# A change to a kernel

A Trainium2 kernel in raw Bass. Each change is traced through the code before it is run; then its result is given, and at the end why.

## The inputs

From the reference program:

~~~python
kernel_name = 'mk_adj_resnorm_d1_adj_r2_8bceb8'
_drawn_inputs = setup_inputs
def setup_inputs(seed: int=0):
    np.random.seed(seed)
    _w = jnp.asarray
    def _rec_inputs():
        import jax
        import jax.numpy as jnp
        _gk = jax.random.key(seed)
        x = -0.0004039 + 1 * jax.random.normal(jax.random.fold_in(_gk, 1), (32, 256, 384), jnp.float32)
        _a = jax.random.bernoulli(jax.random.fold_in(_gk, 2), 0.0625, (32, 256, 256))
        _af = _a.astype(jnp.float32)
        adj = _af
        return (x, adj)
    x, adj = _rec_inputs()
    def _L0_gnn_setup():
        import jax, jax.numpy as jnp
        import numpy as np
        B, S, H, L = (32, 256, 384, 2)
        def _layer_norm(z, a, b, eps=0.001):
            mu = jnp.mean(z, axis=-1, keepdims=True)
            sigma = jnp.std(z, axis=-1, keepdims=True, ddof=1)
            return (z - mu) / (sigma + eps) * a + b
        key = jax.random.key(seed)
        ks = jax.random.split(key, 6)
        hidden_state = jax.random.normal(ks[0], (B, S, H), dtype=jnp.float32)
        adjacency_matrix = (jax.random.uniform(ks[1], (B, S, S)) < 0.2).astype(jnp.float32)
        W_left = 0.05 * jax.random.normal(ks[2], (L, H, H), dtype=jnp.float32)
        W_right = 0.05 * jax.random.normal(ks[3], (L, H, H), dtype=jnp.float32)
        W_lin = 0.05 * jax.random.normal(ks[4], (L, H, H), dtype=jnp.float32)
        b_lin = jnp.zeros((L, H), dtype=jnp.float32)
        ln_a = jnp.ones((L, H), dtype=jnp.float32)
        ln_b = jnp.zeros((L, H), dtype=jnp.float32)
        return {'hidden_state': hidden_state, 'adjacency_matrix': adjacency_matrix, 'W_left': W_left, 'W_right': W_right, 'W_lin': W_lin, 'b_lin': b_lin, 'ln_a': ln_a, 'ln_b': ln_b}
    _L0_gnn_all = _L0_gnn_setup()
    _L0_gnn_in = {k: v for k, v in _L0_gnn_all.items() if k in ('W_left', 'W_right', 'W_lin', 'b_lin', 'ln_a', 'ln_b')}
    del _L0_gnn_all
    return {'x': x, 'adj': adj, 'L0_gnn_W_left': _L0_gnn_in['W_left'], 'L0_gnn_W_right': _L0_gnn_in['W_right'], 'L0_gnn_W_lin': _L0_gnn_in['W_lin'], 'L0_gnn_b_lin': _L0_gnn_in['b_lin'], 'L0_gnn_ln_a': _L0_gnn_in['ln_a'], 'L0_gnn_ln_b': _L0_gnn_in['ln_b']}
def setup_inputs(seed=0):
    import zlib
    import numpy as np
    out = dict(_drawn_inputs(seed))
    spreads = {'L0_gnn_b_lin': (0.0, 0.1), 'L0_gnn_ln_a': (1.0, 0.2), 'L0_gnn_ln_b': (0.0, 0.1)}
    factors = {}
    for name, (base, spread) in spreads.items():
        noise = np.random.default_rng([zlib.crc32(name.encode()), seed]).standard_normal(out[name].shape)
        drawn = base * np.exp(spread * noise) if base else spread * noise
        out[name] = jnp.asarray(drawn.astype(out[name].dtype))
    for name, factor in factors.items():
        out[name] = (out[name] * factor).astype(out[name].dtype)
    return out
~~~

## The kernel

This version passes the check below. Parts that the changes do not touch are left out, as marked.

~~~python
from contextlib import ExitStack
import concourse.bass as bass
from concourse import mybir
F32 = mybir.dt.float32
F32R = mybir.dt.float32r
ALU = mybir.AluOpType
ACT = mybir.ActivationFunctionType
P = 128
PAIR = 2
PHASES = 4
LN_EPS = 1e-3
SUM_EPS = 1e-10
OUT_EPS = 1e-5
PASSES = (("hi", "hi"), ("lo", "hi"), ("hi", "lo"))
class Slot:
    def __init__(self, pair, phase):
        self.pair, self.phase = pair, phase
        self.parity = phase % PAIR
        self.layer = phase // PAIR
        self.batch = pair * PAIR + self.parity
    @staticmethod
    def count(n):
        if isinstance(n, int):
            return max(n, 0)
        assert n.min_val > 0
        return n
    def shift(self, d):
        return Slot(self.pair + (self.phase + d) // PHASES, (self.phase + d) % PHASES)
    def done(self, per_slot, k):
        n = self.pair * (PHASES * per_slot) + (self.phase * per_slot + k)
        return self.count(n)
    def done_batch(self, per_batch, k):
        n = self.pair * (PAIR * per_batch) + (self.parity * per_batch + k)
        return self.count(n)
    def done_own(self, per, k):
        n = self.pair * per + k
        return self.count(n)
def build(nc, x, adj, w_left, w_right, w_lin, b_lin, ln_a, ln_b, out):
    B, S, H = x.shape
    L = w_left.shape[0]
    NS, NH = S // P, H // P
    assert S == 2 * P and H == 3 * P and L == 2 and B % PAIR == 0
    PAIRS = B // PAIR
    TEMPER = float(H) ** 0.5
    SCORES = 3 * P
    HL = H + 2
    DDOF = (H / (H - 1.0)) ** 0.5
    with ExitStack() as ctx:
        def sb(name, shape, dt=F32):
            return ctx.enter_context(nc.sbuf_tensor(name, shape, dt))
        def bank(name, shape):
            return ctx.enter_context(nc.psum_tensor(name, shape, F32))
        def sem(name):
            return ctx.enter_context(nc.semaphore(name))
        def parts(name, shape):
            return {"hi": sb(name + "_hi", shape, F32R), "lo": sb(name + "_lo", shape, F32R)}
        wr = parts("wr", [P, L, NH, H])
        wl = parts("wl", [P, L, NH, H])
        wt = parts("wt", [P, L, NH, H])
        w_stage = sb("w_stage", [P, 3, NH, H])
# ... lines 61 to 68 left out
        half = sb("half", [P, NS])
        neg_half = sb("neg_half", [P, NS])
        x_stage = sb("x_stage", [P, PAIR, NS, H])
        x_res = sb("x_res", [P, PAIR, NS, H])
        adj_stage = sb("adj_stage", [P, PAIR, NS, S])
# ... lines 74 to 98 left out
        out_shift = sb("out_shift", [P, PAIR, NS])
        proj = [bank(f"proj{c}", [P, 2 * S]) for c in range(NH)]
        score = [bank(f"score{j}", [P, 2 * S]) for j in range(NS)]
        ctx_ps = bank("ctx_ps", [P, NS, 2 * S])
        tr = bank("tr", [P, 2 * S])
        tr_bank = [tr[:, 0:S], ctx_ps[:, 0, 0:S], ctx_ps[:, 1, 0:S]]
        w_loaded = [[sem(f"w{l}{n}_loaded") for n in ("right", "left", "lin")] for l in range(L)]
        rows_loaded = sem("rows_loaded")
        x_loaded = [sem(f"x_loaded{p}") for p in range(PAIR)]
        adj_loaded = [sem(f"adj_loaded{p}") for p in range(PAIR)]
        x_copied = [sem(f"x_copied{p}") for p in range(PAIR)]
        stored = [sem(f"stored{p}") for p in range(PAIR)]
        consts_ready = sem("consts_ready")
        ident_filled = sem("ident_filled")
        ones_ready = sem("ones_ready")
        wt_done = sem("wt_done")
        w_hi_ready = sem("w_hi_ready")
        w_lo_ready = sem("w_lo_ready")
        transposed = sem("transposed")
        h_full_ready = sem("h_full_ready")
        ht_hi_ready = sem("ht_hi_ready")
        ht_lo_ready = sem("ht_lo_ready")
        g_done = sem("g_done")
        g_hi_ready = sem("g_hi_ready")
        g_lo_ready = sem("g_lo_ready")
        hl_done = sem("hl_done")
        hl_full_ready = sem("hl_full_ready")
# ... lines 126 to 128 left out
        masked_ready = sem("masked_ready")
        summed_ready = sem("summed_ready")
        exp_ready = sem("exp_ready")
        p_full_ready = sem("p_full_ready")
# ... lines 133 to 141 left out
        adj_done = sem("adj_done")
        adj_t_ready = sem("adj_t_ready")
# ... lines 144 to 148 left out
        out_stats_ready = sem("out_stats_ready")
# ... lines 150 to 153 left out
        out_ready = sem("out_ready")
        def element(dram, b):
            size = dram.shape[1] * dram.shape[2]
            flat = dram.rearrange("b s h -> (b s h)")[bass.ds(b * size, size)]
            return flat.rearrange("(n p h) -> p n h", p=P, h=dram.shape[2])
        def ahead(eng, dram, b, *counts):
            for value in (b * (dram.shape[1] * dram.shape[2] * 4), *counts):
                if not isinstance(value, int):
                    eng.to_reg(value)
        block = ctx.enter_context(nc.Block())
        def run_slots(eng, slot, first, last):
            first()
            for phase in (0, 1):
                slot(Slot(0, phase), at_start=(phase == 0), at_end=False)
            with eng.Fori(0, PAIRS - 1) as pair:
                for phase in (2, 3):
                    slot(Slot(pair, phase), at_start=False, at_end=False)
                for phase in (0, 1):
                    slot(Slot(pair + 1, phase), at_start=False, at_end=False)
            for phase in (2, 3):
                slot(Slot(PAIRS - 1, phase), at_start=False, at_end=(phase == 3))
            last()
        LAST = Slot(PAIRS - 1, PHASES - 1)
        @block.sync
        def _(sp):
            def load(b, parity):
                sp.dma_start(x_stage[:, parity], element(x, b)).then_inc(x_loaded[parity], 16)
                sp.dma_start(adj_stage[:, parity], element(adj, b)).then_inc(adj_loaded[parity], 16)
            def first():
                load(0, 0)
                for n, w in enumerate((w_right, w_left, w_lin)):
                    sp.dma_start(w_stage[:, n], w[0].rearrange("(k p) h -> p k h", p=P)).then_inc(w_loaded[0][n], 16)
                load(1, 1)
                sp.wait_ge(w_lo_ready, 5)
                for n, w in enumerate((w_right, w_left, w_lin)):
                    sp.dma_start(w_stage[:, n], w[1].rearrange("(k p) h -> p k h", p=P)).then_inc(w_loaded[1][n], 16)
            def store(s):
                ahead(sp, out, s.batch, s.done_batch(NS, NS))
                sp.wait_ge(out_ready, s.done_batch(NS, NS))
                sp.dma_start(element(out, s.batch), y[:, s.parity]).then_inc(stored[s.parity], 16)
            def put_by(s, more):
                p = s.parity
                if more:
                    ahead(sp, x, s.batch + PAIR, s.done_own(16, 0), s.done_own(16, 16), s.done(NH, NH),
                          s.done_batch(1, 1))
                    ahead(sp, adj, s.batch + PAIR)
                sp.wait_ge(x_loaded[p], s.done_own(16, 16))
                sp.wait_ge(stored[p], s.done_own(16, 0))
                sp.dma_start(x_res[:, p], x_stage[:, p]).then_inc(x_copied[p], 16)
                if more:
                    sp.wait_ge(x_copied[p], s.done_own(16, 16))
                    sp.wait_ge(transposed, s.done(NH, NH))
                    sp.wait_ge(mask_ready, s.done_batch(1, 1))
                    sp.dma_start(x_stage[:, p], element(x, s.batch + PAIR)).then_inc(x_loaded[p], 16)
                    sp.dma_start(adj_stage[:, p], element(adj, s.batch + PAIR)).then_inc(adj_loaded[p], 16)
            first()
            for phase in (0, 1):
                put_by(Slot(0, phase), True)
            with sp.Fori(0, PAIRS - 2) as pair:
                for phase in (0, 1):
                    store(Slot(pair, phase))
                    put_by(Slot(pair + 1, phase), True)
            for phase in (0, 1):
                store(Slot(PAIRS - 2, phase))
                put_by(Slot(PAIRS - 1, phase), False)
            for phase in (0, 1):
                store(Slot(PAIRS - 1, phase))
            for p in range(PAIR):
                sp.wait_ge(stored[p], 16 * PAIRS)
        @block.tensor
        def _(pe):
            def transpose_lin(l):
                pe.wait_ge(w_loaded[l][2], 16)
                for k in range(NH):
                    if l:
                        pe.wait_ge(hl_full_ready if k < NS else g_lo_ready, k + 1)
                    for o in range(NH):
                        last = nc.tensor.transpose(proj[k][:, o * P:(o + 1) * P],
                                                   w_stage[:, 2, o, k * P:(k + 1) * P], ident[:, :])
                    last.then_inc(wt_done, 1)
            def transpose_h(s):
                if s.layer == 0:
                    pe.wait_ge(x_loaded[s.parity], s.done_own(16, 16))
                    pe.wait_ge(centred_ready, s.done_batch(NS, -NS))
                    src = x_stage[:, s.parity]
                else:
                    pe.wait_ge(z_ready, s.done_batch(NS, NS))
                    src = z
                for k in range(NH):
                    if k == 0:
                        pe.wait_ge(ht_lo_ready, s.done(NH, 1 - NH))
                    for i in range(NS):
                        last = nc.tensor.transpose(tr_bank[k][:, i * P:(i + 1) * P],
                                                   src[:, i, k * P:(k + 1) * P], ident[:, :])
                    last.then_inc(transposed, 1)
            def project(s, c):
                if c < NS:
                    pe.wait_ge(hl_full_ready, s.done(NS, c + 1 - NS))
                for w, at in ((wr, 0), (wl, S)):
                    for k in range(NH):
                        for n, (a, b) in enumerate(PASSES):
                            if c == 0 and at == 0 and n == 0:
                                pe.wait_ge(ht_hi_ready, s.done(NH, k + 1))
                            if c == 0 and at == 0 and n == 2:
                                pe.wait_ge(ht_lo_ready, s.done(NH, k + 1))
                            last = nc.tensor.matmul(proj[c][:, at:at + S],
                                                    w[a][:, s.layer, k, c * P:(c + 1) * P],
                                                    ht[b][:, s.parity, k, :],
                                                    start=(k == 0 and n == 0), stop=(k == NH - 1 and n == 2))
                last.then_inc(g_done, 1)
            def linear(s, i):
                pe.wait_ge(g_lo_ready, s.done(NH, i + 1))
                for k in range(NH):
                    for n, (a, b) in enumerate(PASSES):
                        last = nc.tensor.matmul(proj[i][:, 0:H], ht[a][:, s.parity, k, i * P:(i + 1) * P],
                                                wt[b][:, s.layer, k, :],
                                                start=(k == 0 and n == 0), stop=(k == NH - 1 and n == 2))
                last.then_inc(hl_done, 1)
            def scores(s, j):
                if j == 0:
                    pe.wait_ge(g_lo_ready, s.done(NH, NH))
                    pe.wait_ge(adj_t_ready, s.done_batch(1, 1))
                pe.wait_ge(masked_ready, s.done(NS, j + 1 - NS))
                for k in range(NH):
                    for n, (a, b) in enumerate(PASSES):
                        last = nc.tensor.matmul(score[j][:, 0:SCORES], ht[a][:, s.parity, k, j * P:(j + 1) * P],
                                                g[b][:, k, j * P:j * P + SCORES],
                                                start=(k == 0 and n == 0), stop=(k == NH - 1 and n == 2))
                last.then_inc(score_done, 1)
            def context(s, i):
                if i == 0:
                    pe.wait_ge(p_lo_ready, s.done(NS, NS))
                    pe.wait_ge(hl_lo_ready, s.done(NS, NS))
                    if s is not LAST:
                        pe.wait_ge(ht_lo_ready, s.done(NH, 2 * NH))
                for j in range(NS):
                    q = i if j == 0 else 1 - i
                    for n, (a, b) in enumerate(PASSES):
                        wide = HL if b == "hi" else H
                        last = nc.tensor.matmul(ctx_ps[:, i, 0:wide], pt[a][:, j, q * P:(q + 1) * P],
                                                hl[b][:, s.parity, j, 0:wide],
                                                start=(j == 0 and n == 0), stop=(j == NS - 1 and n == 2))
                last.then_inc(ctx_done, 1)
            def transpose_adj(s):
                pe.wait_ge(adj_loaded[s.parity], s.done_own(16, 16))
                pe.wait_ge(masked_ready, s.done(NS, -NS - 1))
                for j in range(NS):
                    for n in range(NS):
                        i = n if j == 0 else 1 - n
                        last = nc.tensor.transpose(score[0][:, (2 * j + n) * P:(2 * j + n + 1) * P],
                                                   adj_stage[:, s.parity, i, j * P:(j + 1) * P], ident[:, :])
                last.then_inc(adj_done, 1)
            def slot(s, at_start, at_end):
                prev, nxt = s.shift(-1), s.shift(1)
                project(s, 0)
                project(s, 1)
                if not at_start:
                    context(prev, 0)
                    context(prev, 1)
                if not at_end and nxt.layer == 0:
                    transpose_adj(nxt)
                project(s, 2)
                for i in range(NS):
                    linear(s, i)
                if not at_end:
                    transpose_h(nxt)
                scores(s, 0)
                scores(s, 1)
                if at_start:
                    transpose_lin(1)
                    pe.wait_ge(w_lo_ready, 10)
            def first():
                pe.wait_ge(consts_ready, 1)
                pe.wait_ge(ones_ready, PAIR * NS)
                transpose_h(Slot(0, 0))
                transpose_adj(Slot(0, 0))
                transpose_lin(0)
                pe.wait_ge(w_lo_ready, 5)
            def last():
                for i in range(NS):
                    context(LAST, i)
            run_slots(pe, slot, first, last)
        @block.scalar
        def _(act):
            def prepare(l):
                for n, w in enumerate((wr, wl)):
                    act.wait_ge(w_loaded[l][n], 16)
                    nc.scalar.copy(w["hi"][:, l], w_stage[:, n]).then_inc(w_hi_ready, 1)
                for k in range(NH):
                    act.wait_ge(wt_done, NH * l + k + 1)
                    nc.scalar.copy(wt["hi"][:, l, k, :], proj[k][:, 0:H]).then_inc(w_hi_ready, 1)
            def take_h(s):
                act.wait_ge(score_done, s.done(NS, -NS))
                for k in range(NH):
                    act.wait_ge(transposed, s.done(NH, k + 1))
                    if s.layer == 0:
                        nc.scalar.copy(ht["hi"][:, s.parity, k, :], tr_bank[k]).then_inc(ht_hi_ready, 1)
                    else:
                        nc.scalar.activation(h_full[:, k, :], tr_bank[k], ACT.Relu, bias=c_col[:, k:k + 1],
                                             scale=a_col[:, k:k + 1]).then_inc(h_full_ready, 1)
            def take_g(s, c):
                act.wait_ge(g_done, s.done(NH, c + 1))
                act.wait_ge(score_done, s.done(NS, 0))
                nc.scalar.copy(g["hi"][:, c, :], proj[c][:, :]).then_inc(g_hi_ready, 1)
            def take_hl(s, i):
                act.wait_ge(hl_full_ready, s.done(NS, i + 1))
                act.wait_ge(ctx_done, s.done(NS, -NS))
                nc.scalar.copy(hl["hi"][:, s.parity, i, 0:H], hl_full[:, i, :]).then_inc(hl_hi_ready, 1)
            def exponent(s, j):
                act.wait_ge(summed_ready, s.done(NS, j + 1))
                act.wait_ge(p_full_ready, s.done(NS, j + 1 - NS))
                nc.scalar.activation(expd[:, j, :], masked[:, j, 0:S], ACT.Exp,
                                     scale=1.0 / TEMPER).then_inc(exp_ready, 1)
            def take_p(s, j):
                act.wait_ge(p_full_ready, s.done(NS, j + 1))
                act.wait_ge(ctx_done, s.done(NS, 0))
                nc.scalar.copy(pt["hi"][:, j, :], p_full[:, j, :]).then_inc(p_hi_ready, 1)
            def normalise(s):
                act.wait_ge(shift_ready, s.done(1, 1))
                act.wait_ge(transposed, s.done(NH, 2 * NH))
                for i in range(NS):
                    nc.scalar.activation(z[:, i, :], ctx_ps[:, i, 0:H], ACT.Identity, bias=shift[:, i:i + 1],
                                         scale=inv_std[:, i:i + 1]).then_inc(z_ready, 1)
            def finish(s):
                act.wait_ge(out_shift_ready, s.done_batch(1, 1))
                for i in range(NS):
                    nc.scalar.activation(y[:, s.parity, i, :], y[:, s.parity, i, :], ACT.Identity,
                                         bias=out_shift[:, s.parity, i:i + 1],
                                         scale=out_inv[:, s.parity, i:i + 1]).then_inc(out_ready, 1)
            def take_adj(s):
                act.wait_ge(adj_done, s.done_batch(1, 1))
                act.wait_ge(p_full_ready, s.done(NS, -NS))
                nc.scalar.copy(adj_t[:, s.parity],
                               score[0][:, :].rearrange("p (j q) -> p j q", j=NS)).then_inc(adj_t_ready, 1)
            def slot(s, at_start, at_end):
                prev, before, nxt = s.shift(-1), s.shift(-2), s.shift(1)
                if not at_start:
                    exponent(prev, 1)
                    take_p(prev, 1)
                take_g(s, 0)
                take_g(s, 1)
                if not at_end and nxt.layer == 0:
                    take_adj(nxt)
                if not at_start and prev.layer == 0:
                    normalise(prev)
                take_g(s, 2)
                if before.layer == 1 and not (isinstance(s.pair, int) and s.pair == 0):
                    finish(before)
                for i in range(NS):
                    take_hl(s, i)
                if not at_end:
                    take_h(nxt)
                exponent(s, 0)
                take_p(s, 0)
                if at_start:
                    prepare(1)
            def first():
                act.dma_start(a_col[:, :], ln_a[0].rearrange("(k p) -> p k", p=P),
                              allow_slow_non_contiguous=True).then_inc(rows_loaded, 16)
                act.dma_start(c_col[:, :], ln_b[0].rearrange("(k p) -> p k", p=P),
                              allow_slow_non_contiguous=True).then_inc(rows_loaded, 16)
                for l in range(L):
                    act.dma_start(b_row[:, l, :], b_lin[l].partition_broadcast(P)).then_inc(rows_loaded, 16)
                act.dma_start(a_row[:, :], ln_a[1].partition_broadcast(P)).then_inc(rows_loaded, 16)
                act.dma_start(c_row[:, :], ln_b[1].partition_broadcast(P)).then_inc(rows_loaded, 16)
                take_h(Slot(0, 0))
                take_adj(Slot(0, 0))
                prepare(0)
                act.wait_ge(rows_loaded, 6 * 16)
            def last():
                exponent(LAST, 1)
                take_p(LAST, 1)
                finish(LAST.shift(-1))
                finish(LAST)
            run_slots(act, slot, first, last)
        @block.vector
        def _(dve):
            def prepare(l):
                for n, w in enumerate((wr, wl)):
                    dve.wait_ge(w_hi_ready, 5 * l + n + 1)
                    nc.vector.tensor_tensor(w["lo"][:, l], w_stage[:, n], w["hi"][:, l].bitcast(F32),
                                            ALU.subtract).then_inc(w_lo_ready, 1)
                for k in range(NH):
                    dve.wait_ge(w_hi_ready, 5 * l + k + 3)
                    nc.vector.tensor_tensor(wt["lo"][:, l, k, :], proj[k][:, 0:H], wt["hi"][:, l, k, :].bitcast(F32),
                                            ALU.subtract).then_inc(w_lo_ready, 1)
            def split_h(s):
                for k in range(NH):
                    hi, lo = (ht[a][:, s.parity, k, :] for a in ("hi", "lo"))
                    if s.layer == 1:
                        dve.wait_ge(h_full_ready, s.done_batch(NH, k + 1))
                        nc.vector.tensor_copy(hi, h_full[:, k, :]).then_inc(ht_hi_ready, 1)
                    dve.wait_ge(ht_hi_ready, s.done(NH, k + 1))
                    nc.vector.tensor_tensor(lo, h_full[:, k, :] if s.layer else tr_bank[k], hi.bitcast(F32),
                                            ALU.subtract).then_inc(ht_lo_ready, 1)
            def split_g(s, c):
                dve.wait_ge(g_hi_ready, s.done(NH, c + 1))
                nc.vector.tensor_tensor(g["lo"][:, c, :], proj[c][:, :], g["hi"][:, c, :].bitcast(F32),
                                        ALU.subtract).then_inc(g_lo_ready, 1)
            def add_bias(s, i):
                dve.wait_ge(hl_done, s.done(NS, i + 1))
                dve.wait_ge(hl_lo_ready, s.done(NS, i + 1 - NS))
                nc.vector.tensor_tensor(hl_full[:, i, :], proj[i][:, 0:H], b_row[:, s.layer, :],
                                        ALU.add).then_inc(hl_full_ready, 1)
            def mask_scores(s, j):
                dve.wait_ge(score_done, s.done(NS, j + 1))
                dve.wait_ge(mask_ready, s.done_batch(1, 1))
                dve.wait_ge(exp_ready, s.done(NS, j + 1 - NS))
                nc.vector.tensor_tensor(masked[:, j, :], score[j][:, 0:SCORES], mask[:, s.parity, j, :],
                                        ALU.mult).then_inc(masked_ready, 1)
                dve.wait_ge(masked_ready, s.done(NS, j + 1))
                nc.vector.tensor_tensor(masked[:, j, 0:P], masked[:, j, 0:P], masked[:, j, 2 * P:3 * P],
                                        ALU.add).then_inc(summed_ready, 1)
            def weigh(s, j):
                dve.wait_ge(exp_ready, s.done(NS, j + 1))
                nc.vector.tensor_tensor(p_full[:, j, :], expd[:, j, :], adj_t[:, s.parity, j, :],
                                        ALU.mult).then_inc(p_full_ready, 1)
            def split_p(s, j):
                dve.wait_ge(p_hi_ready, s.done(NS, j + 1))
                nc.vector.tensor_tensor(pt["lo"][:, j, :], p_full[:, j, :], pt["hi"][:, j, :].bitcast(F32),
                                        ALU.subtract).then_inc(p_lo_ready, 1)
            def norm_scalars(s):
                for i in range(NS):
                    dve.wait_ge(ctx_done, s.done(NS, i + 1))
                    nc.vector.bn_stats(stats[:, i, :], ctx_ps[:, i, 0:H]).then_inc(stats_ready, 1)
                dve.wait_ge(stats_ready, s.done(NS, NS))
                nc.vector.tensor_scalar(sum_eps[:, :], ctx_ps[:, :, H], LN_EPS, LN_EPS * SUM_EPS, ALU.mult,
                                        ALU.add).then_inc(moments_ready, 1)
                for i in range(NS):
                    nc.vector.bn_aggr(moments[:, i, :], stats[:, i, :]).then_inc(moments_ready, 1)
                dve.wait_ge(std_ready, s.done(1, 1))
                dve.wait_ge(moments_ready, s.done(3, 3))
                nc.vector.scalar_tensor_tensor(denom[:, :], std[:, :], DDOF, sum_eps[:, :], ALU.mult,
                                               ALU.add).then_inc(denom_ready, 1)
                dve.wait_ge(denom_ready, s.done(1, 1))
                nc.vector.reciprocal(inv_std[:, :], denom[:, :]).then_inc(inv_ready, 1)
                dve.wait_ge(inv_ready, s.done(1, 1))
                if s.layer == 0:
                    nc.vector.scalar_tensor_tensor(shift[:, :], moments[:, :, 0], -1.0, inv_std[:, :], ALU.mult,
                                                   ALU.mult).then_inc(shift_ready, 1)
                else:
                    nc.vector.scalar_tensor_tensor(shift[:, :], moments[:, :, 0], -1.0, inv_std[:, :], ALU.mult,
                                                   ALU.mult).then_inc(shift_ready, 1)
            def centre(s):
                dve.wait_ge(x_copied[s.parity], s.done_own(16, 16))
                for i in range(NS):
                    nc.vector.scalar_tensor_tensor(y[:, s.parity, i, :], ctx_ps[:, i, 0:H], moments[:, i, 0:1],
                                                   a_row[:, :], ALU.subtract, ALU.mult).then_inc(centred_ready, 1)
            def scale(s, i):
                yi = y[:, s.parity, i, :]
                dve.wait_ge(centred_ready, s.done_batch(NS, i + 1))
                nc.vector.scalar_tensor_tensor(yi, yi, inv_std[:, i:i + 1], c_row[:, :], ALU.mult,
                                               ALU.add).then_inc(scaled_ready, 1)
            def add_residual(s, i):
                yi = y[:, s.parity, i, :]
                dve.wait_ge(scaled_ready, s.done_batch(NS, i + 1))
                nc.vector.scalar_tensor_tensor(yi, yi, 0.0, x_res[:, s.parity, i, :], ALU.max,
                                               ALU.add).then_inc(resid_ready, 1)
            def measure(s, i):
                dve.wait_ge(resid_ready, s.done_batch(NS, i + 1))
                nc.vector.bn_stats(out_stats[:, i, :], y[:, s.parity, i, :]).then_inc(out_stats_ready, 1)
            def out_variance(s):
                for i in range(NS):
                    nc.vector.bn_aggr(out_moments[:, i, :], out_stats[:, i, :]).then_inc(out_moments_ready, 1)
                dve.wait_ge(out_moments_ready, s.done_batch(NS, NS))
                nc.vector.tensor_scalar(out_var[:, s.parity, :], out_moments[:, :, 1], OUT_EPS, None,
                                        ALU.add).then_inc(out_var_ready, 1)
                nc.vector.tensor_copy(out_mean[:, s.parity, :], out_moments[:, :, 0]).then_inc(out_var_ready, 1)
            def out_scalars(s):
                dve.wait_ge(out_inv_ready, s.done_batch(1, 1))
                nc.vector.scalar_tensor_tensor(out_shift[:, s.parity, :], out_mean[:, s.parity, :], -1.0,
                                               out_inv[:, s.parity, :], ALU.mult,
                                               ALU.mult).then_inc(out_shift_ready, 1)
            def slot(s, at_start, at_end):
                prev, before, nxt = s.shift(-1), s.shift(-2), s.shift(1)
                output = not at_start and prev.layer == 1
                output_before = before.layer == 1 and not (isinstance(s.pair, int) and s.pair == 0)
                if not at_start:
                    mask_scores(prev, 1)
                    split_p(prev, 0)
                    weigh(prev, 1)
                    if output_before:
                        dve.wait_ge(out_stats_ready, before.done_batch(NS, NS))
                    split_p(prev, 1)
                    if output_before:
                        out_variance(before)
                split_g(s, 0)
                split_g(s, 1)
                if not at_start:
                    norm_scalars(prev)
                    if output:
                        centre(prev)
                split_g(s, 2)
                if output_before:
# ... lines 548 to 553 left out
                    add_residual(prev, 0)
                add_bias(s, 1)
                if output:
                    add_residual(prev, 1)
                if not at_end:
                    split_h(nxt)
                if output:
                    measure(prev, 0)
                mask_scores(s, 0)
                if output:
                    measure(prev, 1)
                weigh(s, 0)
                if at_start:
                    prepare(1)
            def first():
                ones = [hl["hi"][:, p, i, H:HL].bitcast(F32) for p in range(PAIR) for i in range(NS)]
                for t in ones:
                    nc.vector.memset(t, 1.0).then_inc(ones_ready, 1)
                split_h(Slot(0, 0))
                prepare(0)
                dve.wait_ge(rows_loaded, 6 * 16)
            def last():
                before = LAST.shift(-1)
                mask_scores(LAST, 1)
                split_p(LAST, 0)
                weigh(LAST, 1)
                dve.wait_ge(out_stats_ready, before.done_batch(NS, NS))
                split_p(LAST, 1)
                out_variance(before)
                norm_scalars(LAST)
                out_scalars(before)
                centre(LAST)
                for i in range(NS):
                    scale(LAST, i)
                for i in range(NS):
                    add_residual(LAST, i)
                for i in range(NS):
                    measure(LAST, i)
                dve.wait_ge(out_stats_ready, LAST.done_batch(NS, NS))
                out_variance(LAST)
                out_scalars(LAST)
            run_slots(dve, slot, first, last)
        @block.gpsimd
        def _(pool):
            def deviation(s):
                pool.wait_ge(moments_ready, s.done(3, 3))
                pool.wait_ge(denom_ready, s.done(1, 0))
                nc.gpsimd.tensor_tensor(std[:, :], moments[:, :, 1], half[:, :], ALU.pow).then_inc(std_ready, 1)
            def out_deviation(s):
                pool.wait_ge(out_var_ready, s.done_batch(2, 2))
                nc.gpsimd.tensor_tensor(out_inv[:, s.parity, :], out_var[:, s.parity, :], neg_half[:, :],
                                        ALU.pow).then_inc(out_inv_ready, 1)
            def split_hl(s, i):
                pool.wait_ge(hl_hi_ready, s.done(NS, i + 1))
                nc.gpsimd.tensor_tensor(hl["lo"][:, s.parity, i, 0:H], hl_full[:, i, :],
                                        hl["hi"][:, s.parity, i, 0:H].bitcast(F32),
                                        ALU.subtract).then_inc(hl_lo_ready, 1)
            def make_mask(s):
                m, a, at = mask[:, s.parity], adj_stage[:, s.parity], adj_t[:, s.parity]
                pool.wait_ge(adj_t_ready, s.done_batch(1, 1))
                pool.wait_ge(masked_ready, s.done(NS, -NS))
                diagonal = a.rearrange("p n (m q) -> p (n m) q", q=P)[:, 0::NS + 1, :]
                nc.gpsimd.tensor_tensor(m[:, :, 0:P], diagonal, later[:, :, :], ALU.mult)
                nc.gpsimd.tensor_tensor(m[:, :, 2 * P:3 * P], at[:, :, 0:P], not_later[:, :, :], ALU.mult)
                nc.gpsimd.tensor_copy(m[:, 0, P:2 * P], a[:, 0, P:2 * P])
                nc.gpsimd.tensor_copy(m[:, 1, P:2 * P], at[:, 1, P:2 * P]).then_inc(mask_ready, 1)
            def slot(s, at_start, at_end):
                prev, nxt = s.shift(-1), s.shift(1)
                before = s.shift(-2)
                if before.layer == 1 and not (isinstance(s.pair, int) and s.pair == 0):
                    out_deviation(before)
                if not at_start:
                    deviation(prev)
                if not at_end and nxt.layer == 0:
                    make_mask(nxt)
                for i in range(NS):
                    split_hl(s, i)
            def first():
                nc.gpsimd.memset(half[:, :], 0.5)
                nc.gpsimd.memset(neg_half[:, :], -0.5)
                nc.gpsimd.memset(ident[:, :], 1.0).then_inc(ident_filled, 1)
                pool.wait_ge(ident_filled, 1)
                nc.gpsimd.affine_select(out=ident[:, :], in_=ident[:, :], pattern=[[-1, P]], compare_op=ALU.is_equal,
                                        fill=0.0, base=0, channel_multiplier=1).then_inc(consts_ready, 1)
                nc.gpsimd.memset(later[:, :, :], 1.0).then_inc(ident_filled, 1)
                nc.gpsimd.memset(not_later[:, :, :], 1.0).then_inc(ident_filled, 1)
                pool.wait_ge(ident_filled, 3)
                for j in range(NS):
                    nc.gpsimd.affine_select(out=later[:, j, :], in_=later[:, j, :], pattern=[[1, P]],
                                            compare_op=ALU.is_gt, fill=0.0, base=0,
                                            channel_multiplier=-1).then_inc(consts_ready, 1)
                    nc.gpsimd.affine_select(out=not_later[:, j, :], in_=not_later[:, j, :], pattern=[[-1, P]],
                                            compare_op=ALU.is_ge, fill=0.0, base=0,
                                            channel_multiplier=1).then_inc(consts_ready, 1)
                pool.wait_ge(consts_ready, 1 + 2 * NS)
                make_mask(Slot(0, 0))
            def last():
                out_deviation(LAST.shift(-1))
                deviation(LAST)
                out_deviation(LAST)
            run_slots(pool, slot, first, last)
_INS = ["x", "adj", "L0_gnn_W_left", "L0_gnn_W_right", "L0_gnn_W_lin", "L0_gnn_b_lin", "L0_gnn_ln_a", "L0_gnn_ln_b"]
def kernel(**inputs):
# ... lines 657 to 662 left out
    for name in _INS:
        a = _np.ascontiguousarray(inputs[name])
        arrays[f"in_{name}"] = a
        args.append(nc.dram_tensor(f"in_{name}", a.shape, _mybir.dt.from_np(a.dtype), kind="ExternalInput").ap())
    out = nc.dram_tensor("out_0", inputs["x"].shape, _mybir.dt.float32, kind="ExternalOutput").ap()
# ... lines 668 to 671 left out
~~~

## The check

Each version is built for the chip and then run in the instruction-level simulator with its race detector on. The run must end, and the outputs must be finite and agree with the reference within bounds. A version can fail by a data race, a semaphore race, a deadlock, NaN or inf, wrong values, a read of memory that it has not written, or a refusal by the build. The simulator fills memory that was never written with NaN and refuses most reads of bytes that still belong to an earlier tile. The race detector takes semaphore waits and drains, with what follows from them, as order. Queue order serves between TensorE's matmuls and transposes, except in the row-tile case below; on another engine it does not order a compute instruction's write after an earlier compute instruction's read, whatever the distance. It also counts as data races, when nothing orders them, two engines on one PSUM bank and 32-partition quadrant, reads included; two matmuls from different row tiles of one tiling mode into one bank and quadrant; and two Pool instructions in which different Q7 cores both read or both write the same 16 partitions, the cores being counted from each operand's start partition. A wait on an engine's compute instruction covers its earlier compute instructions. Most reads of SBUF or PSUM bytes last written under another tensor's name are refused, padding included.

## Change 1, to the kernel above

~~~diff
--- before.py
+++ after.py
@@ -102,6 +102,7 @@
         ctx_ps = bank("ctx_ps", [P, NS, 2 * S])
         tr = bank("tr", [P, 2 * S])
         tr_bank = [tr[:, 0:S], ctx_ps[:, 0, 0:S], ctx_ps[:, 1, 0:S]]
+        lin_bank = [[score[1][:, 0:H], ctx_ps[:, 0, 0:H], ctx_ps[:, 1, 0:H]], [proj[c][:, 0:H] for c in range(NH)]]
         w_loaded = [[sem(f"w{l}{n}_loaded") for n in ("right", "left", "lin")] for l in range(L)]
         rows_loaded = sem("rows_loaded")
         x_loaded = [sem(f"x_loaded{p}") for p in range(PAIR)]
@@ -112,6 +113,8 @@
         ident_filled = sem("ident_filled")
         ones_ready = sem("ones_ready")
         wt_done = sem("wt_done")
+        wt_hi_ready = sem("wt_hi_ready")
+        wt_lo_ready = sem("wt_lo_ready")
         w_hi_ready = sem("w_hi_ready")
         w_lo_ready = sem("w_lo_ready")
         transposed = sem("transposed")
@@ -176,17 +179,24 @@
         LAST = Slot(PAIRS - 1, PHASES - 1)
         @block.sync
         def _(sp):
-            def load(b, parity):
-                sp.dma_start(x_stage[:, parity], element(x, b)).then_inc(x_loaded[parity], 16)
-                sp.dma_start(adj_stage[:, parity], element(adj, b)).then_inc(adj_loaded[parity], 16)
+            def load_x(b):
+                sp.dma_start(x_stage[:, b], element(x, b)).then_inc(x_loaded[b], 16)
+            def load_adj(b):
+                sp.dma_start(adj_stage[:, b], element(adj, b)).then_inc(adj_loaded[b], 16)
+            def load_w(l, n, w):
+                sp.dma_start(w_stage[:, n], w[l].rearrange("(k p) h -> p k h", p=P)).then_inc(w_loaded[l][n], 16)
             def first():
-                load(0, 0)
-                for n, w in enumerate((w_right, w_left, w_lin)):
-                    sp.dma_start(w_stage[:, n], w[0].rearrange("(k p) h -> p k h", p=P)).then_inc(w_loaded[0][n], 16)
-                load(1, 1)
-                sp.wait_ge(w_lo_ready, 5)
-                for n, w in enumerate((w_right, w_left, w_lin)):
-                    sp.dma_start(w_stage[:, n], w[1].rearrange("(k p) h -> p k h", p=P)).then_inc(w_loaded[1][n], 16)
+                load_x(0)
+                load_w(0, 1, w_left)
+                load_w(0, 2, w_lin)
+                load_adj(0)
+                load_x(1)
+                load_adj(1)
+                for n, w in enumerate((w_right, w_left)):
+                    sp.wait_ge(w_lo_ready, n + 1)
+                    load_w(1, n, w)
+                sp.wait_ge(wt_done, NH)
+                load_w(1, 2, w_lin)
             def store(s):
                 ahead(sp, out, s.batch, s.done_batch(NS, NS))
                 sp.wait_ge(out_ready, s.done_batch(NS, NS))
@@ -225,10 +235,14 @@
             def transpose_lin(l):
                 pe.wait_ge(w_loaded[l][2], 16)
                 for k in range(NH):
-                    if l:
-                        pe.wait_ge(hl_full_ready if k < NS else g_lo_ready, k + 1)
+                    if l == 0:
+                        pe.wait_ge(ht_lo_ready, k + 1)
+                    elif k < NS:
+                        pe.wait_ge(hl_full_ready, k + 1)
+                    else:
+                        pe.wait_ge(g_lo_ready, k + 1)
                     for o in range(NH):
-                        last = nc.tensor.transpose(proj[k][:, o * P:(o + 1) * P],
+                        last = nc.tensor.transpose(lin_bank[l][k][:, o * P:(o + 1) * P],
                                                    w_stage[:, 2, o, k * P:(k + 1) * P], ident[:, :])
                     last.then_inc(wt_done, 1)
             def transpose_h(s):
@@ -249,11 +263,18 @@
             def project(s, c):
                 if c < NS:
                     pe.wait_ge(hl_full_ready, s.done(NS, c + 1 - NS))
+                if s.phase == 1 and isinstance(s.pair, int):
+                    pe.wait_ge(wt_lo_ready, NH + c + 1)
                 for w, at in ((wr, 0), (wl, S)):
                     for k in range(NH):
                         for n, (a, b) in enumerate(PASSES):
                             if c == 0 and at == 0 and n == 0:
                                 pe.wait_ge(ht_hi_ready, s.done(NH, k + 1))
+                            if c == 0 and k == 0 and n < 2:
+                                if a == "hi":
+                                    pe.wait_ge(w_hi_ready, 2 * s.layer + at // S + 1)
+                                else:
+                                    pe.wait_ge(w_lo_ready, 2 * s.layer + at // S + 1)
                             if c == 0 and at == 0 and n == 2:
                                 pe.wait_ge(ht_lo_ready, s.done(NH, k + 1))
                             last = nc.tensor.matmul(proj[c][:, at:at + S],
@@ -262,6 +283,8 @@
                                                     start=(k == 0 and n == 0), stop=(k == NH - 1 and n == 2))
                 last.then_inc(g_done, 1)
             def linear(s, i):
+                if i == 0:
+                    pe.wait_ge(wt_lo_ready, NH * (s.layer + 1))
                 pe.wait_ge(g_lo_ready, s.done(NH, i + 1))
                 for k in range(NH):
                     for n, (a, b) in enumerate(PASSES):
@@ -296,7 +319,10 @@
                 last.then_inc(ctx_done, 1)
             def transpose_adj(s):
                 pe.wait_ge(adj_loaded[s.parity], s.done_own(16, 16))
-                pe.wait_ge(masked_ready, s.done(NS, -NS - 1))
+                if isinstance(s.pair, int) and s.pair == 0:
+                    pe.wait_ge(adj_t_ready, s.done_batch(1, 0))
+                else:
+                    pe.wait_ge(masked_ready, s.done(NS, -NS - 1))
                 for j in range(NS):
                     for n in range(NS):
                         i = n if j == 0 else 1 - n
@@ -307,6 +333,9 @@
                 prev, nxt = s.shift(-1), s.shift(1)
                 project(s, 0)
                 project(s, 1)
+                if at_start:
+                    transpose_lin(0)
+                    transpose_adj(s)
                 if not at_start:
                     context(prev, 0)
                     context(prev, 1)
@@ -321,27 +350,24 @@
                 scores(s, 1)
                 if at_start:
                     transpose_lin(1)
-                    pe.wait_ge(w_lo_ready, 10)
             def first():
                 pe.wait_ge(consts_ready, 1)
                 pe.wait_ge(ones_ready, PAIR * NS)
                 transpose_h(Slot(0, 0))
-                transpose_adj(Slot(0, 0))
-                transpose_lin(0)
-                pe.wait_ge(w_lo_ready, 5)
             def last():
                 for i in range(NS):
                     context(LAST, i)
             run_slots(pe, slot, first, last)
         @block.scalar
         def _(act):
-            def prepare(l):
+            def take_w(l):
                 for n, w in enumerate((wr, wl)):
                     act.wait_ge(w_loaded[l][n], 16)
                     nc.scalar.copy(w["hi"][:, l], w_stage[:, n]).then_inc(w_hi_ready, 1)
+            def take_lin(l):
                 for k in range(NH):
                     act.wait_ge(wt_done, NH * l + k + 1)
-                    nc.scalar.copy(wt["hi"][:, l, k, :], proj[k][:, 0:H]).then_inc(w_hi_ready, 1)
+                    nc.scalar.copy(wt["hi"][:, l, k, :], lin_bank[l][k]).then_inc(wt_hi_ready, 1)
             def take_h(s):
                 act.wait_ge(score_done, s.done(NS, -NS))
                 for k in range(NH):
@@ -389,8 +415,11 @@
                 prev, before, nxt = s.shift(-1), s.shift(-2), s.shift(1)
                 if not at_start:
                     exponent(prev, 1)
+                    take_p(prev, 0)
                     take_p(prev, 1)
                 take_g(s, 0)
+                if at_start:
+                    take_lin(0)
                 take_g(s, 1)
                 if not at_end and nxt.layer == 0:
                     take_adj(nxt)
@@ -404,10 +433,11 @@
                 if not at_end:
                     take_h(nxt)
                 exponent(s, 0)
-                take_p(s, 0)
                 if at_start:
-                    prepare(1)
+                    take_lin(1)
+                    take_w(1)
             def first():
+                act.dma_start(w_stage[:, 0], w_right[0].rearrange("(k p) h -> p k h", p=P)).then_inc(w_loaded[0][0], 16)
                 act.dma_start(a_col[:, :], ln_a[0].rearrange("(k p) -> p k", p=P),
                               allow_slow_non_contiguous=True).then_inc(rows_loaded, 16)
                 act.dma_start(c_col[:, :], ln_b[0].rearrange("(k p) -> p k", p=P),
@@ -417,26 +447,23 @@
                 act.dma_start(a_row[:, :], ln_a[1].partition_broadcast(P)).then_inc(rows_loaded, 16)
                 act.dma_start(c_row[:, :], ln_b[1].partition_broadcast(P)).then_inc(rows_loaded, 16)
                 take_h(Slot(0, 0))
+                take_w(0)
                 take_adj(Slot(0, 0))
-                prepare(0)
                 act.wait_ge(rows_loaded, 6 * 16)
             def last():
                 exponent(LAST, 1)
+                take_p(LAST, 0)
                 take_p(LAST, 1)
                 finish(LAST.shift(-1))
                 finish(LAST)
             run_slots(act, slot, first, last)
         @block.vector
         def _(dve):
-            def prepare(l):
-                for n, w in enumerate((wr, wl)):
-                    dve.wait_ge(w_hi_ready, 5 * l + n + 1)
-                    nc.vector.tensor_tensor(w["lo"][:, l], w_stage[:, n], w["hi"][:, l].bitcast(F32),
-                                            ALU.subtract).then_inc(w_lo_ready, 1)
+            def split_lin(l):
                 for k in range(NH):
-                    dve.wait_ge(w_hi_ready, 5 * l + k + 3)
-                    nc.vector.tensor_tensor(wt["lo"][:, l, k, :], proj[k][:, 0:H], wt["hi"][:, l, k, :].bitcast(F32),
-                                            ALU.subtract).then_inc(w_lo_ready, 1)
+                    dve.wait_ge(wt_hi_ready, NH * l + k + 1)
+                    nc.vector.tensor_tensor(wt["lo"][:, l, k, :], lin_bank[l][k], wt["hi"][:, l, k, :].bitcast(F32),
+                                            ALU.subtract).then_inc(wt_lo_ready, 1)
             def split_h(s):
                 for k in range(NH):
                     hi, lo = (ht[a][:, s.parity, k, :] for a in ("hi", "lo"))
@@ -530,14 +557,19 @@
                 output_before = before.layer == 1 and not (isinstance(s.pair, int) and s.pair == 0)
                 if not at_start:
                     mask_scores(prev, 1)
+                    weigh(prev, 0)
+                    weigh(prev, 1)
                     split_p(prev, 0)
-                    weigh(prev, 1)
-                    if output_before:
-                        dve.wait_ge(out_stats_ready, before.done_batch(NS, NS))
                     split_p(prev, 1)
-                    if output_before:
-                        out_variance(before)
+                if output_before:
+                    measure(before, 0)
+                    measure(before, 1)
+                    dve.wait_ge(out_stats_ready, before.done_batch(NS, NS))
                 split_g(s, 0)
+                if output_before:
+                    out_variance(before)
+                if at_start:
+                    split_lin(0)
                 split_g(s, 1)
                 if not at_start:
                     norm_scalars(prev)
@@ -557,28 +589,29 @@
                     add_residual(prev, 1)
                 if not at_end:
                     split_h(nxt)
-                if output:
-                    measure(prev, 0)
                 mask_scores(s, 0)
-                if output:
-                    measure(prev, 1)
-                weigh(s, 0)
                 if at_start:
-                    prepare(1)
+                    split_lin(1)
             def first():
                 ones = [hl["hi"][:, p, i, H:HL].bitcast(F32) for p in range(PAIR) for i in range(NS)]
                 for t in ones:
                     nc.vector.memset(t, 1.0).then_inc(ones_ready, 1)
                 split_h(Slot(0, 0))
-                prepare(0)
+                for n, w in enumerate((wr, wl)):
+                    dve.wait_ge(w_hi_ready, n + 1)
+                    nc.vector.tensor_tensor(w["lo"][:, 0], w_stage[:, n], w["hi"][:, 0].bitcast(F32),
+                                            ALU.subtract).then_inc(w_lo_ready, 1)
                 dve.wait_ge(rows_loaded, 6 * 16)
             def last():
                 before = LAST.shift(-1)
                 mask_scores(LAST, 1)
+                weigh(LAST, 0)
+                weigh(LAST, 1)
                 split_p(LAST, 0)
-                weigh(LAST, 1)
+                split_p(LAST, 1)
+                for i in range(NS):
+                    measure(before, i)
                 dve.wait_ge(out_stats_ready, before.done_batch(NS, NS))
-                split_p(LAST, 1)
                 out_variance(before)
                 norm_scalars(LAST)
                 out_scalars(before)
@@ -628,13 +661,18 @@
                     make_mask(nxt)
                 for i in range(NS):
                     split_hl(s, i)
+                if at_start:
+                    for n, w in enumerate((wr, wl)):
+                        pool.wait_ge(w_hi_ready, 2 + n + 1)
+                        nc.gpsimd.tensor_tensor(w["lo"][:, 1], w_stage[:, n], w["hi"][:, 1].bitcast(F32),
+                                                ALU.subtract).then_inc(w_lo_ready, 1)
             def first():
-                nc.gpsimd.memset(half[:, :], 0.5)
-                nc.gpsimd.memset(neg_half[:, :], -0.5)
                 nc.gpsimd.memset(ident[:, :], 1.0).then_inc(ident_filled, 1)
                 pool.wait_ge(ident_filled, 1)
                 nc.gpsimd.affine_select(out=ident[:, :], in_=ident[:, :], pattern=[[-1, P]], compare_op=ALU.is_equal,
                                         fill=0.0, base=0, channel_multiplier=1).then_inc(consts_ready, 1)
+                nc.gpsimd.memset(half[:, :], 0.5)
+                nc.gpsimd.memset(neg_half[:, :], -0.5)
                 nc.gpsimd.memset(later[:, :, :], 1.0).then_inc(ident_filled, 1)
                 nc.gpsimd.memset(not_later[:, :, :], 1.0).then_inc(ident_filled, 1)
                 pool.wait_ge(ident_filled, 3)
~~~

### Trace

1. Hunks in order.
- `lin_bank`: layer 0 of the transposed w_lin goes to score[1], ctx_ps bank 0, ctx_ps bank 1; layer 1 goes to proj[0..2].
- New semaphores `wt_hi_ready`, `wt_lo_ready`; `w_hi_ready`/`w_lo_ready` now count two per layer.
- SP `first`: loads reordered; w_stage reloads wait on w_lo_ready 1, 2 and wt_done 3.
- PE `transpose_lin`, `project`, `linear`: new waits. `transpose_adj`: adj_t_ready for pair 0. Slot 0 now holds transpose_lin(0) and transpose_adj(s).
- ACT: `take_w`, `take_lin`; take_p(·,0) moves into the next slot; w_right[0] is loaded on ACT's queue.
- DVE: `split_lin`; weigh(·,0) and measure move into the next slot; out_variance moves behind split_g(s,0).
- Pool: the layer-1 lo parts of wr, wl; half/neg_half memsets moved.

2. w_stage reload: does `load_w(1, 0)` overwrite bytes still being read? Index 0 is loaded by ACT's DMA, copied by take_w(0) (w_hi 1), and subtracted by DVE after `dve.wait_ge(w_hi_ready, n + 1)` (w_lo 1). SP's wait on w_lo 1 covers both readers. Index 1 has the same chain with 2. Index 2 is read only by PE, and `sp.wait_ge(wt_done, NH)` covers it. Each load has its own semaphore, so 16 means landed. Closed.

3. `w_lo_ready` has two incrementers, DVE (1, 2) and Pool (3, 4). Can Pool's meet SP's or PE's wait for 2? Pool waits w_hi_ready 3, from take_w(1), which ACT issues after exponent(0,0). That waited summed_ready 1 from DVE's slot 0, after both DVE subtractions in `first`. So DVE's increments precede Pool's on every schedule. PE's repeated waits for 1 and 2 in slot 1 find values already reached. No ambiguity.

4. Layer-0 banks. transpose_lin(0), k=1 writes ctx_ps bank 0, which held tr_bank[1] of slot 0. `pe.wait_ge(ht_lo_ready, k + 1)` waits 2, and DVE's subtraction followed ACT's copy, so both readers are finished. k=2 waits 3. score[1] is fresh. ACT reads `lin_bank[l][k]` after wt_done k+1, DVE after wt_hi k+1, so the two never read one bank together. The next writers are transpose_h(slot 1) into ctx_ps and scores(0,1) into score[1]; both follow linear(0,0)'s wait `NH * (s.layer + 1)` = 3 on wt_lo_ready. Ordered.

5. Layer-1 banks. proj[0], proj[1] wait hl_full_ready 1, 2 (add_bias has read them); proj[2] waits g_lo_ready 3. Slot 1's project(c) overwrites them; `s.phase == 1 and isinstance(s.pair, int)` matches only Slot(0,1), and it waits wt_lo 4, 5, 6, one per bank. linear in phase 2 waits 6. The removed `pe.wait_ge(w_lo_ready, 10)` is replaced by these and by the project waits.

6. project weights: for c=0, k=0, n=0 is hi and waits w_hi 2·layer+at//S+1; n=1 is lo and waits w_lo likewise. Layer 0: 1 then 2; layer 1: 3 then 4. Later c and k follow in PE order. All four parts are written before their first read.

7. score[0] at the start. transpose_adj(slot 0) writes all 512 columns with no wait, on a fresh bank. transpose_adj(slot 1) waits adj_t_ready 1, so ACT has read the first. scores(0,0) waits only adj_t_ready 1: might it overwrite slot 1's transpose before take_adj(slot 1)? It also waits g_lo_ready 3, from split_g(0,2), which waited g_hi 3 from take_g(0,2); ACT issues that after take_adj(nxt), and a wait on an engine's compute instruction covers its earlier compute instructions. No overwrite. In the loop s.pair is symbolic and the old masked_ready wait stands.

8. Deadlock in the first trip. ACT: take_h, take_w(0), take_adj(0). take_adj needs adj_done 1, which PE reaches after project(0,0), project(0,1) and transpose_lin(0). Those need ht, w_hi 2, w_lo 2 and w_loaded[0][2], none of them behind take_adj. ACT then runs take_g 0, take_lin(0), take_g 1, take_adj(1); DVE runs split_g 0, split_lin(0), split_g 1: matching order. PE then runs linear, transpose_h(1), scores, transpose_lin(1). DVE's mask_scores(0,0) feeds exponent(0,0); then take_lin(1) feeds split_lin(1), which ends before slot 1's first DVE work. take_w(1) needs SP's reloads, satisfied by w_lo 2. Pool stops for w_hi 3, 4 only after split_hl; ACT reaches take_w(1) without needing more from Pool. It advances.

9. weigh(prev,0) late. DVE slot s: mask_scores(prev,1), weigh 0, weigh 1, split 0, split 1. ACT: exponent(prev,1), take_p 0, take_p 1. exponent(prev,1) needs summed_ready of mask_scores(prev,1) and p_full of the slot before, so there is no cycle. p_full write after read on one engine: weigh(s,0) overwrites what split_p(s−1,0) read. Its wait on exp_ready follows exponent(s,0), which waited summed_ready of mask_scores(s,0), issued after that split. For j=1 the chain goes through mask_scores(s,1). expd[0] is rewritten after `p_full_ready ≥ done(NS, 1-NS)`, which is weigh(s−1,0). take_adj's p_full wait for slot nxt−2 = prev is met by weigh(prev,1), now early in the slot.

10. Does moving take_p(s,0) lose an order ACT relied on for h_full? exponent(s,0) still waits on summed_ready, which DVE issues after split_h(nxt). That order survives.

11. measure late. Phase 0 measures phase 2's result, phase 1 measures phase 3's; `last` measures before and LAST. Reads of y wait resid_ready. centre(prev) writes the other parity. out_stats is rewritten after out_variance's wait on out_moments_ready, which covers both bn_aggr reads. out_moments is rewritten a slot later; weigh's exp_ready wait there covers all DVE work of the preceding slot through mask_scores(prev,1). In `last`, out_scalars(before) waits out_inv_ready, and Pool had waited for both out_var increments. The symbolic minimum for before at pair+1, phase 0 is 0·4+1 = 1, so `count` holds. Lines 548 to 553 are left out; out_scalars(before) and scale presumably lie there but are not judged.

12. Pool operands: the w subtraction reads and writes SBUF only, shape [P, NH, H], with F32R output as split_hl has. GpSimd's lack of PSUM access, stated in the Trainium skill's "PSUM — Partial Sum Buffer", is not touched. half and neg_half precede Pool's wait on ident_filled 3, which covers them before deviation. `lin_bank` slices are 384 fp32, within one 512-fp32 bank.

13. Weighing: no fault was found. The riskiest access is the layer-0 w_lin transpose in borrowed score and ctx_ps banks, closed by `pe.wait_ge(wt_lo_ready, NH * (s.layer + 1))` and the ht_lo_ready k+1 waits. Next is w_lo_ready shared by DVE and Pool, closed by exponent(0,0) standing before take_w(1). The forecast is a pass.

Verdict before the run: it passes the check (chance of passing: 82 in 100).

### Result

The version passed the check.

## Why change 1 passed

A near version failed with a data race:

~~~text
PsumBankConflict: PSUM bank conflict (core 0): Activation READ(score0) and the earlier PE WRITE(score0) both use PSUM bank 3, partitions 0-31, and nothing orders them: the earlier instruction is PE instruction #59 and engine Activation is only synchronized with PE instructions through #55.
Prior Instruction I-274 :  PE Matmult out=[dt.float32@score0_set+384:[[512, 128], [1, 128]]] in=[dt.float32@ident_set:[[128, 128], [1, 128]], dt.float32@adj_stage_set+640:[[1024, 128], [1, 128]]] start_tensor_calc=True stop_tensor_calc=True is_transpose=True tile_size=(128, 128) tile_position=(0, 0)  update:S[adj_done]++1
[cut]
~~~

From that version to this one:

~~~diff
--- before.py
+++ after.py
@@ -264,4 +264,6 @@
                 if c < NS:
                     pe.wait_ge(hl_full_ready, s.done(NS, c + 1 - NS))
+                if s.phase == 1 and isinstance(s.pair, int):
+                    pe.wait_ge(wt_lo_ready, NH + c + 1)
                 for w, at in ((wr, 0), (wl, S)):
                     for k in range(NH):
@@ -318,5 +320,8 @@
             def transpose_adj(s):
                 pe.wait_ge(adj_loaded[s.parity], s.done_own(16, 16))
-                pe.wait_ge(masked_ready, s.done(NS, -NS - 1))
+                if isinstance(s.pair, int) and s.pair == 0:
+                    pe.wait_ge(adj_t_ready, s.done_batch(1, 0))
+                else:
+                    pe.wait_ge(masked_ready, s.done(NS, -NS - 1))
                 for j in range(NS):
                     for n in range(NS):
~~~

The easiest place to break is bank `score[0]` at the start. In slot 0, PE now runs `transpose_adj(s)` and soon afterwards `transpose_adj(nxt)`, and both fill all 512 columns of that bank. ACT's `take_adj(Slot(0, 0))` must read it between the two.

The loop's wait gives nothing for Slot(0, 1): `s.done(NS, -NS - 1)` is 2 - 3 = -1, which `count` turns into 0. The passing version uses `pe.wait_ge(adj_t_ready, s.done_batch(1, 0))`. For Slot(0, 1) that is 1, ACT's first finished copy.

The message fits the near version. Its PE write takes `adj_stage_set+640`, which is 512 + 128, so parity 1, i = 0, j = 1. It writes `score0_set+384`, the fourth block, and increments `adj_done`: the last of Slot(0, 1)'s four transposes, #59. ACT is synchronized through #55, the last transpose of Slot(0, 0), reached by its wait on `adj_done` for 1. The message does not name the ACT line, but `take_adj` holds ACT's only read of `score[0]`, and the call for Slot(0, 1) waits for `adj_done` at 2, so the read is `take_adj(Slot(0, 0))`.

The rule is the checker's: two engines on one PSUM bank and quadrant need an order, reads included. The Trainium skill's PSUM page reports the same collision on the chip, a TensorE write against a ScalarE read included.

The trace in hindsight. The forecast was right. Step 7 decided it: "transpose_adj(slot 1) waits adj_t_ready 1, so ACT has read the first." Step 13 named other accesses as riskiest, yet this was the one the near version failed on.

Step 7 is false in "writes all 512 columns with no wait": slot 0's call waits for `adj_loaded` at 16; only its `adj_t_ready` count is 0. The conclusion stands, since the bank was fresh.

The other numbers recount correctly, among them 4, 5, 6 in step 5, and 3 and 4 in steps 3 and 6. The pass settles, for the checker, the doubts on borrowed banks, shared `w_lo_ready` and deadlock. Step 11 left lines 548 to 553 unjudged.

To carry over. When start-up work on a PSUM bank is moved so that two fills come close together, evaluate each reused loop wait for the first trips. Where the count falls to 0 or below, find what else orders the second fill after the reader, such as a wait on the reader's own semaphore between the fills.
